# A change to a kernel

A Trainium2 kernel in raw Bass. Each change is traced through the code before it is run; then its result is given, and at the end why.

## The inputs

From the reference program:

~~~python
kernel_name = 'mk_dlrm_tower_d1_rec_r8_147a77'
~~~

The reference program's inputs, by name, type and shape:

~~~text
dense_ctx: float32 [512, 16]
ids: int32 [512, 16]
tbl_0: float32 [1250, 256]
tbl_1: float32 [1250, 256]
tbl_2: float32 [12500, 256]
tbl_3: float32 [1000, 256]
tbl_4: float32 [12500, 256]
tbl_5: float32 [1250, 256]
tbl_6: float32 [12500, 256]
tbl_7: float32 [1000, 256]
tbl_8: float32 [1250, 256]
tbl_9: float32 [1250, 256]
tbl_10: float32 [1250, 256]
tbl_11: float32 [12500, 256]
tbl_12: float32 [12500, 256]
tbl_13: float32 [1250, 256]
tbl_14: float32 [12500, 256]
tbl_15: float32 [12500, 256]
W_top1: float32 [64, 512]
b_top1: float32 [512]
W_top2: float32 [512, 256]
b_top2: float32 [256]
W_top3: float32 [256, 1]
L0_rec_Ws: float32 [3, 16, 256]
L0_rec_bs: float32 [3, 16]
~~~

## The kernel

This version passes the check below. Lines that stand in the diff are not repeated here, as marked.

~~~python
from contextlib import ExitStack
import numpy as np
import concourse.bass as bass
from concourse import mybir
F32 = mybir.dt.float32
# ... lines 6 to 11 stand in the diff
NT = 4
UB = NT * GB
NU = B // UB
NV = 4
EH = 64
NC = E // EH
NQ = 2
HB = UB // NQ
HC = P
CB = 2
SB = NQ * CB
NJ = 4
TR = P // NJ
PAIRS = F * (F - 1) // 2
# ... lines 26 to 31 stand in the diff
KROWS = ROWS + F
VOCAB = [1250, 1250, 12500, 1000, 12500, 1250, 12500, 1000, 1250, 1250, 1250, 12500, 12500, 1250,
# ... lines 34 to 56 stand in the diff
def psum_done(piece):
    _, phase, c = piece
# ... lines 59 to 75 stand in the diff
    with ctx:
        def sb(name, shape, dt=F32):
            return ctx.enter_context(nc.sbuf_tensor(name, shape, dt))
        def pb(name, shape):
            return ctx.enter_context(nc.psum_tensor(name, shape, F32))
        def sem(name):
            return ctx.enter_context(nc.semaphore(name))
        ids_sb = sb("ids_sb", [P, B // GB], I32)
        vocab_sb = sb("vocab_sb", [P, 3])
        idf = sb("idf", [P, B // GB])
        idw = sb("idw", [P, B // GB])
        idx = sb("idx", [P, B // GB], I32)
        X = sb("X", [P, NV, NT, E])
        XT = sb("XT", [P, NV, NQ, NC, HC])
        PR = sb("PR", [P, 2, NQ, NC, GB, COLS])
# ... lines 91 to 98 stand in the diff
        sel_sb = sb("sel_sb", [P, 2 * NJ, TR])
        w0_sb = sb("w0_sb", [P, NC, TR])
        w1l_sb = sb("w1l_sb", [P, NC, TR])
        w2l_sb = sb("w2l_sb", [P, NC, TR])
        b0row_sb = sb("b0row_sb", [1, TR])
        minus_half = sb("minus_half", [1, CB * F])
        bias_sb = sb("bias_sb", [P, 3])
        floor_sb = sb("floor_sb", [P, 3])
        lifted_sb = sb("lifted_sb", [P, 3])
        bias2 = sb("bias2", [P, 1])
        w1_sb = sb("w1_sb", [KROWS, H1])
        b1_sb = sb("b1_sb", [P, HC1])
        w2_sb = sb("w2_sb", [P, HC1, H2])
        b2_sb = sb("b2_sb", [P, HC2])
        w3_sb = sb("w3_sb", [P, HC2])
        H = sb("H", [KROWS, B])
        h1 = sb("h1", [P, HC1, B])
        h2 = sb("h2", [P, HC2, B])
        y_sb = sb("y_sb", [1, B])
        T = pb("T", [P, 2, NQ, NC, HC])
        Y = pb("Y", [P, 2, 512])
# ... lines 120 to 125 stand in the diff
        ident_in = sem("ident_in")
        bias_in = sem("bias_in")
        spread_in = sem("spread_in")
        consts_in = sem("consts_in")
        weights_in = sem("weights_in")
        dense_in = sem("dense_in")
        index_ready = sem("index_ready")
        dve_step = sem("dve_step")
        bias2_ready = sem("bias2_ready")
        minus_half_ready = sem("minus_half_ready")
        gathered = [[sem(f"gathered{v}{q}") for q in range(NQ)] for v in range(NV)]
        transposed = sem("transposed")
        xt_ready = sem("xt_ready")
        squared = sem("squared")
        dve_products = sem("dve_products")
        pool_products = sem("pool_products")
        u_ready = sem("u_ready")
        u_read = sem("u_read")
        y_ready = sem("y_ready")
        z0_ready = sem("z0_ready")
        mask_ready = sem("mask_ready")
        zx_ready = sem("zx_ready")
        zb_ready = sem("zb_ready")
# ... lines 149 to 157 stand in the diff
                eng.wait_ge(s, value)
        def halves_filled(n):
            return NQ * (n + 1)
        def dve_done(n, h=NQ - 1):
# ... lines 162 to 205 stand in the diff
            k, phase, c = piece
            if phase in (SELECT, OUTPUT):
                return H[0:ROWS, samples(k)] if phase == SELECT else y_sb[:, samples(k)]
            return (h1 if phase == HIDDEN1 else h2)[:, c, samples(k)]
        def piece_bias(piece):
            _, phase, c = piece
            return (b1_sb if phase == HIDDEN1 else b2_sb)[:, c:c + 1]
        block = ctx.enter_context(nc.Block())
        @block.sync
        def _(sp):
            sp.dma_start(ids_sb[:], ids).then_inc(ids_in, 16)
            sp.dma_start(ident_sb[:], ident).then_inc(ident_in, 16)
            sp.dma_start(bias_sb[:], bias).then_inc(bias_in, 16)
            for tile, src in ((w1l_sb, w1l), (w2l_sb, w2l), (w0_sb, w0), (mask_g_sb, mask_g),
                              (b0row_sb, b0row)):
                sp.dma_start(tile[:], src).then_inc(consts_in, 16)
            sp.wait_ge(xt_ready, 1)
            sp.dma_start(spread_sb[:], spread).then_inc(spread_in, 16)
            sp.wait_ge(xt_ready, 2 * NQ)
            for tile, src in ((sel_sb, sel), (w1_sb, w1), (b1_sb, b1), (w2_sb, w2), (b2_sb, b2),
# ... lines 226 to 232 stand in the diff
        def multiply(eng, pr, x0, x1, rect):
            h, f0, f1 = rect
            first = FIRST_PAIR[h]
            pr = pr[:, :, first:first + F // 2 * h].rearrange("q n (k f g) -> q n k f g", f=h, g=h)
            if (f0, f1) == (0, h):
                pr = pr.rearrange("q n k f g -> q n k (f g)")
            else:
                pr = pr[:, :, 0, f0:f1, :]
            x0 = x0.rearrange("q (n f x) -> q n f x", f=2 * h, x=1)[:, :, f0:f1, :]
            x1 = x1.rearrange("q (n x g) -> q n x g", g=2 * h, x=1)[:, :, :, h:2 * h]
            shape = [P, x0.shape[1], f1 - f0, h]
            return eng.tensor_tensor(pr, x0.broadcast_to(shape), x1.broadcast_to(shape), ALU.mult)
        def views(n, qs):
            if len(qs) == NQ:
                return (PR[:, n % 2, :, :, :, :].rearrange("q h c b s -> q (h c b) s"),
                        T[:, n % 2, :, :, :].rearrange("q h c n -> q (h c n)"),
                        XT[:, n % NV, :, :, :].rearrange("q h c n -> q (h c n)"))
            h = qs[0]
            return (PR[:, n % 2, h, :, :, :].rearrange("q c b s -> q (c b) s"),
                    T[:, n % 2, h, :, :].rearrange("q c n -> q (c n)"),
                    XT[:, n % NV, h, :, :].rearrange("q c n -> q (c n)"))
        @block.gpsimd
        def _(pool):
            def gather(n):
                wait(pool, transposed, halves_filled(n - NV))
                for g in range(NT):
                    pool.indirect_dma_start(
                        out=X[:, n % NV, g, :], out_offset=None, in_=table,
                        in_offset=bass.IndirectOffsetOnAxis(
                            ap=idx[:, NT * n + g:NT * n + g + 1], axis=0),
                    ).then_inc(gathered[n % NV][g // 2], 16)
            pool.wait_ge(index_ready, 1)
            gather(0)
            pool.wait_ge(index_ready, 2)
            gather(1)
            gather(2)
            for n in range(1, NU):
                wait(pool, y_ready, 2 * (n - 1))
                for qs in ([[0], [1]] if n == NU - 1 else [[0, 1]]):
                    pool.wait_ge(xt_ready, NQ * n + qs[-1] + 1)
                    pr, _, x = views(n, qs)
# ... lines 274 to 279 stand in the diff
                act.wait_ge(transposed, NQ * n + qs[-1] + 1)
                wait(act, dve_products, dve_done(n - NV))
                wait(act, pool_products, pool_done(n - NV))
                wait(act, u_ready, n - NV + 1)
                _, t, x = views(n, qs)
                act.activation(x, t, ACT.Copy).then_inc(xt_ready, len(qs))
            def square(n):
                wait(act, y_ready, 2 * (n - 1))
                act.wait_ge(xt_ready, halves_filled(n))
                pr, _, x = views(n, (0, 1))
                act.activation(pr[:, :, PAIRS:COLS], x.rearrange("q (n f) -> q n f", f=F), ACT.Square,
                               scale=ROOT_HALF).then_inc(squared, 1)
            def read_u(n):
                act.wait_ge(u_ready, n + 1)
                at = n * P
                act.activation(U[:, at:at + 3 * P].rearrange("q (k w) -> q k w", k=2)[:, :, 0:SB * F],
                               YD[:, 0:P].rearrange("q (k w) -> q k w", k=2), ACT.Copy)\
                    .then_inc(u_read, 1)
            def sum_y(n, h):
                act.wait_ge(y_ready, 2 * n + h + 1)
                for b in range(CB):
                    y = Y[:, h, b * COLS:(b + 1) * COLS]
                    k = CB * h + b
# ... lines 303 to 315 stand in the diff
                act.wait_ge(mlp_psum[k], psum_done(bank_done(piece)))
                if phase in (SELECT, OUTPUT):
                    ins = act.activation(piece_sbuf(piece), piece_psum(piece), ACT.Copy)
                else:
                    ins = act.activation(piece_sbuf(piece), piece_psum(piece), ACT.Relu,
                                         bias=piece_bias(piece))
                ins.then_inc(mlp_sbuf[k], 1)
            act.dma_start(vocab_sb[:], vocab).then_inc(vocab_in, 16)
            fill(0, (0,))
# ... lines 325 to 336 stand in the diff
                if n >= 1:
                    sum_y(n - 1, 0)
# ... lines 339 to 371 stand in the diff
            def link(ins):
                chain[0] += 1
                ins.then_inc(dve_step, 1)
                dve.wait_ge(dve_step, chain[0])
            dve.wait_ge(ids_in, 16)
            dve.wait_ge(vocab_in, 16)
            for cols in (slice(0, NT), slice(NT, B // GB)):
                link(dve.tensor_scalar(idw[:, cols], ids_sb[:, cols], 0.0, vocab_sb[:, 0:1], ALU.is_lt,
                                       ALU.mult))
                link(dve.scalar_tensor_tensor(out=idf[:, cols], in0=idw[:, cols],
                                              scalar=vocab_sb[:, 1:2], in1=ids_sb[:, cols],
                                              op0=ALU.add, op1=ALU.add))
                dve.tensor_scalar(idx[:, cols], idf[:, cols], vocab_sb[:, 1:2], vocab_sb[:, 2:3],
                                  ALU.max, ALU.min).then_inc(index_ready, 1)
            dve.memset(minus_half[:], -0.5).then_inc(minus_half_ready, 1)
            link(dve.memset(zz[:, 0, SB:2 * SB], 0.0))
            dve.wait_ge(bias_in, 16)
            dve.tensor_scalar(bias2[:], bias_sb[:, 0:1], 2.0, None, ALU.mult)\
# ... lines 390 to 433 stand in the diff
            for n in range(NU):
                wait(dve, y_ready, 2 * (n - 1))
                left = [(8, pool_rows(n), 8)] if pool_rows(n) < 8 else []
                if n == 0:
                    for q in range(NQ):
                        dve.wait_ge(xt_ready, q + 1)
                        for rect in [(4, 0, 4)] + left + [(2, 0, 2), (1, 0, 1)]:
                            last = products(n, [q], rect)
                    last.then_inc(dve_products, 1)
                elif n < NU - 1:
                    dve.wait_ge(xt_ready, halves_filled(n))
                    for rect in left:
                        products(n, [0, 1], rect)
# ... lines 447 to 492 stand in the diff
                wait(pe, xt_ready, halves_filled(n - 2))
                wait(pe, dve_products, dve_done(n - 2))
                for h in range(NQ):
                    pe.wait_ge(gathered[n % NV][h], 32 * (n // NV + 1))
                    for c in range(NC):
                        last = pe.transpose(
                            T[:, n % 2, h, c, :],
                            X[:, n % NV, 2 * h:2 * h + 2, :].rearrange("q g (e c) -> q c (g e)", c=NC)
                            [:, c, :], ident_sb[:])
                    last.then_inc(transposed, 1)
# ... lines 503 to 509 stand in the diff
                    wait_sbuf(pe, done)
                for piece in MLP_STEPS.get(n, []):
                    tower(piece)
                for l, w in enumerate((w1l_sb, w2l_sb)):
                    for c in range(NC):
                        for j in range(NJ):
                            last = pe.matmul(
                                YD[TR * j:TR * j + TR, SB * F * l:SB * F * (l + 1)], w[:, c, :],
                                XT[:, n % NV, :, c, CB * F * j:CB * F * (j + 1)],
                                start=c == 0, stop=c == NC - 1)
                last.then_inc(u_ready, 1)
            def contract(n, h):
                pe.wait_ge(dve_products, dve_done(n, h))
                wait(pe, pool_products, pool_done(n, h))
                pe.wait_ge(squared, n + 1)
                wait(pe, z0_ready, 2 * (n - 1) + h + 1)
                for c in range(NC):
                    for j in range(NJ):
                        pe.matmul(
                            Y[TR * j:TR * j + TR, h, 0:YC], w0_sb[:, c, :],
                            PR[:, n % 2, h, c, CB * j:CB * (j + 1), :].rearrange("q b s -> q (b s)"),
                            start=c == 0, stop=False)
                for j in range(NJ):
                    out_d = Y[TR * j:TR * j + TR, h, 0:YC].rearrange("q (b s) -> q b s", b=CB)
                    last = pe.matmul(out_d[:, :, PAIRS:COLS], b0row_sb[:],
# ... lines 535 to 560 stand in the diff
                        last = pe.matmul(to[:, :, 4 * h + j, :], sel_sb[:, 2 * j + h, :],
                                         src.rearrange("q n (d b) -> q n d b", b=CB),
                                         start=True, stop=True)
                return last
            def tower(piece):
                k, phase, c = piece
                to = piece_psum(piece)
# ... lines 568 to 574 stand in the diff
                elif phase == HIDDEN2:
                    for q in range(HC1):
                        wait_sbuf(pe, (k, HIDDEN1, q))
                        last = pe.matmul(to, w2_sb[:, q, c * P:(c + 1) * P], h1[:, q, cols],
                                         start=q == 0, stop=q == HC1 - 1)
                else:
                    for q in range(HC2):
                        wait_sbuf(pe, (k, HIDDEN2, q))
                        last = pe.matmul(to, w3_sb[:, q:q + 1], h2[:, q, cols], start=q == 0,
                                         stop=q == HC2 - 1)
                last.then_inc(mlp_psum[k], 1)
            pe.wait_ge(ident_in, 16)
            transpose(0)
            pe.wait_ge(consts_in, 16 * 5)
            pe.wait_ge(minus_half_ready, 1)
            transpose(1)
            for n in range(NU):
                if n >= 1:
                    contract(n - 1, 0)
                if n == 1:
                    pe.matmul(mask_g_ps, ident_sb[:], mask_g_sb[:], start=True, stop=True)\
                        .then_inc(mask_ready, 1)
                if n == 2:
                    pe.wait_ge(spread_in, 16)
                if n >= 2:
                    spread_rows(n - 2)
                if n >= 1:
# ... lines 602 to 634 stand in the diff
    p = np.arange(P)
    first = np.concatenate([[0], np.cumsum(VOCAB)[:-1]])
    vocab = np.stack([np.tile(v, GB) for v in (np.array(VOCAB), first, first + np.array(VOCAB) - 1)],
                     axis=1).astype(f32)
    def stationary(l):
        w = np.zeros((2, EH, NC, 2, F), f32)
        for h in range(2):
            w[h, :, :, h, :] = a["L0_rec_Ws"][l].T.reshape(EH, NC, F)
        return w.reshape(P, NC, TR)
    group = p // F
    sel = np.zeros((P, 2 * NJ, TR), f32)
    sel[p, group, p % F] = 1
    bs = a["L0_rec_bs"]
    w1 = np.zeros((KROWS, H1), f32)
    for l in range(3):
        w1[TR * l:TR * l + F] = a["W_top1"][F * l:F * l + F]
    w1[ROWS:] = a["W_top1"][3 * F:]
    return {
        "table": np.concatenate([a[f"tbl_{f}"] for f in range(F)], axis=0),
        "ids": a["ids"].reshape(B // GB, P).T, "vocab": vocab,
        "ident": np.eye(P, dtype=f32),
        "mask_g": (p[:, None] % F == np.arange(F)).astype(f32),
        "spread": (group[:, None] == group[None, :]).astype(f32),
        "sel": sel,
        "w0": stationary(0), "w1l": stationary(1), "w2l": stationary(2),
        "b0row": np.tile(bs[0], 2)[None, :],
        "bias": np.stack([np.tile(b, P // F) for b in bs], axis=1),
        "w1": w1, "b1": a["b_top1"].reshape(H1 // P, P).T,
        "w2": a["W_top2"].reshape(H1 // P, P, H2).transpose(1, 0, 2),
        "b2": a["b_top2"].reshape(H2 // P, P).T,
        "w3": a["W_top3"].reshape(H2 // P, P).T,
        "dense": a["dense_ctx"].T,
    }
def kernel(**inputs):
    import concourse.bacc as bacc
    from concourse.bass_utils import run_bass_kernel_spmd
    nc = bacc.Bacc("TRN2", target_bir_lowering=False, num_devices=1)
    arrays, args = {}, {}
    for name, v in layout(inputs).items():
        v = np.ascontiguousarray(v)
        arrays[f"in_{name}"] = v
        args[name] = nc.dram_tensor(f"in_{name}", v.shape, mybir.dt.from_np(v.dtype),
                                    kind="ExternalInput").ap()
    out = nc.dram_tensor("out_0", (1, B), F32, kind="ExternalOutput").ap()
    build(nc, out=out, **args)
    r = run_bass_kernel_spmd(nc, [arrays], core_ids=[0])
    return r.results[0]["out_0"].reshape(B, 1)
~~~

## The check

Each version is built for the chip and then run in the instruction-level simulator with its race detector on. The run must end, and the outputs must be finite and agree with the reference within bounds. A version can fail by a data race, a semaphore race, a deadlock, NaN or inf, wrong values, a read of memory that it has not written, or a refusal by the build. The simulator fills memory that was never written with NaN and refuses most reads of bytes that still belong to an earlier tile.

## Change 1, to the kernel above

~~~diff
--- before.py
+++ after.py
@@ -6,6 +6,7 @@
 I32 = mybir.dt.int32
 ACT = mybir.ActivationFunctionType
 ALU = mybir.AluOpType
+AX = mybir.AxisListType
 B, F, E = 512, 16, 256
 P = 128
 GB = P // F
@@ -26,6 +27,7 @@
 COLS = PAIRS + F
 YC = CB * COLS
 NS = NU + 1
+NPR = 3
 H1, H2 = 512, 256
 HC1, HC2 = H1 // P, H2 // P
 ROWS = 96
@@ -34,23 +36,30 @@
          12500, 12500]
 FIRST_PAIR = {8: 0, 4: 64, 2: 96, 1: 112}
 ROOT_HALF = float(np.sqrt(np.float32(0.5)))
-POOL_ROWS = {0: 0, NU - 2: 6, NU - 1: 6}
-TAIL_SHARE = {(NU - 2, 0): 2, (NU - 1, 0): 2, (NU, 1): 2}
-CU = 4
-CW = CU * UB
+POOL_ROWS = {0: 0, NU - 2: 6, NU - 1: 7}
+STAGES = [(s, l) for s in range(NU + 1) for l in range(2) if 0 <= s - l < NU]
+SPREADS = [tuple(h for h in STAGES if h[0] == s) for s in range(NU - 1)] + [(h,) for h in STAGES[-3:]]
+FOLDS = [((NU - 3, 1), (0, SB)), ((NU - 2, 1), (0, SB)), ((NU - 1, 1), (2, SB))]
+DVE_SUMS = [(NU - 1, 0), (NU, 1)]
+ACT_SUMS = [h for h in STAGES if (h, (0, SB)) not in FOLDS and h != (NU - 4, 1)]
+ACT_SUMS.insert(ACT_SUMS.index((NU - 3, 0)) + 1, (NU - 4, 1))
+DVE_BLOCKS = 2
+CHUNKS = [(0, 3), (3, 3), (6, 3), (9, 4), (13, 3)]
+LAST = len(CHUNKS) - 1
 SELECT, HIDDEN1, HIDDEN2, OUTPUT = range(4)
 FIRST_PIECE = (0, 1, 1 + HC1, 1 + HC1 + HC2)
-DVE_PIECES = [(2, HIDDEN1, 0), (2, HIDDEN1, 1), (3, HIDDEN1, 1), (3, HIDDEN1, 3), (3, HIDDEN2, 1)]
+DVE_PIECES = [(3, HIDDEN2, 0), (3, HIDDEN2, 1), (LAST, HIDDEN1, 1), (LAST, HIDDEN1, 3), (LAST, HIDDEN2, 1)]
+def layer_pieces(k, phase):
+    return [(k, phase, c) for c in range((1, HC1, HC2, 1)[phase])]
 MLP_STEPS = {
-    7: [(0, SELECT, 0)],
-    8: [(0, HIDDEN1, 0), (0, HIDDEN1, 1), (0, HIDDEN1, 2)],
-    9: [(0, HIDDEN1, 3)],
-    10: [(0, HIDDEN2, 0)],
-    11: [(0, HIDDEN2, 1), (1, SELECT, 0)],
-    12: [(1, HIDDEN1, 0), (1, HIDDEN1, 1), (1, HIDDEN1, 2)],
-    13: [(1, HIDDEN1, 3), (0, OUTPUT, 0)],
-    14: [(1, HIDDEN2, 0)],
-    15: [(1, HIDDEN2, 1), (2, SELECT, 0)],
+    6: layer_pieces(0, SELECT),
+    7: layer_pieces(0, HIDDEN1),
+    8: layer_pieces(0, HIDDEN2),
+    9: layer_pieces(0, OUTPUT) + layer_pieces(1, SELECT),
+    10: layer_pieces(1, HIDDEN1),
+    11: layer_pieces(1, HIDDEN2),
+    12: layer_pieces(1, OUTPUT) + layer_pieces(2, SELECT),
+    13: layer_pieces(2, HIDDEN1),
 }
 def pool_rows(n):
     return POOL_ROWS.get(n, 4)
@@ -59,17 +68,8 @@
     return FIRST_PIECE[phase] + c + 1
 def sbuf_done(piece):
     k, phase, c = piece
-    of = [(k, p, q) for p, n in enumerate((1, HC1, HC2, 1)) for q in range(n)]
+    of = sum((layer_pieces(k, p) for p in range(4)), [])
     return sum((q in DVE_PIECES) == (piece in DVE_PIECES) for q in of[:of.index(piece) + 1])
-def halves_of(s):
-    return [l for l in range(2) if 0 <= s - l < NU]
-def halves_before(s):
-    return sum(len(halves_of(k)) for k in range(s))
-def act_share(s, l):
-    return TAIL_SHARE.get((s, l), SB)
-STAGES = [(s, l) for s in range(NS) for l in halves_of(s)]
-ACT_SUMS = STAGES[:-4] + [(NU - 1, 0), (NU - 2, 1), (NU - 1, 1), (NU, 1)]
-OUTERS = STAGES
 def build(nc, table, ids, vocab, ident, mask_g, spread, sel, w0, w1l, w2l, b0row, bias,
           w1, b1, w2, b2, w3, dense, out):
     ctx = ExitStack()
@@ -91,8 +91,8 @@
         U = sb("U", [P, (NS + 2) * 2 * SB * F])
         zz = sb("zz", [P, NS + 1, 2 * SB])
         z2 = sb("z2", [P, NU, SB])
-        zx = sb("zx", [P, 2 * SB, F])
-        prod = sb("prod", [P, 2, 2 * SB, F, F])
+        zx = sb("zx", [P, 3 * SB, F])
+        prod = sb("prod", [P, NPR, 2 * SB, F, F])
         ident_sb = sb("ident_sb", [P, P])
         mask_g_sb = sb("mask_g_sb", [P, F])
         spread_sb = sb("spread_sb", [P, P])
@@ -120,6 +120,7 @@
         YD = pb("YD", [P, 512])
         ZB = pb("ZB", [P, 512])
         zb = ZB[:, 0:2 * SB * F].rearrange("q (b g) -> q b g", g=F)
+        zb_last = Y[:, 0, 0:SB * F].rearrange("q (b g) -> q b g", g=F)
         mask_g_ps = ZB[:, P:P + F]
         ids_in = sem("ids_in")
         vocab_in = sem("vocab_in")
@@ -149,9 +150,12 @@
         prod_ready = sem("prod_ready")
         act_summed = sem("act_summed")
         dve_summed = sem("dve_summed")
-        mlp_psum = [sem(f"mlp_psum{k}") for k in range(NU // CU)]
-        mlp_sbuf = [sem(f"mlp_sbuf{k}") for k in range(NU // CU)]
-        mlp_dve = [sem(f"mlp_dve{k}") for k in range(NU // CU)]
+        pool_step = sem("pool_step")
+        folded = sem("folded")
+        fold_summed = sem("fold_summed")
+        mlp_psum = [sem(f"mlp_psum{k}") for k in range(len(CHUNKS))]
+        mlp_sbuf = [sem(f"mlp_sbuf{k}") for k in range(len(CHUNKS))]
+        mlp_dve = [sem(f"mlp_dve{k}") for k in range(len(CHUNKS))]
         stored = sem("stored")
         def wait(eng, s, value):
             if value > 0:
@@ -162,44 +166,59 @@
             return n + 1 if n < NU - 1 else NU + h
         def pool_done(n, h=NQ - 1):
             return n if n < NU - 1 else NU - 1 + h
-        def stage_blocks(s):
-            ls = halves_of(s)
-            return SB * ls[0], SB * (ls[-1] + 1)
-        def outer_done(s, l):
-            return OUTERS.index((s, l)) + 1
-        def act_done(s, l):
-            return ACT_SUMS.index((s, l)) + 1
-        def dve_sums_done(s, l):
-            return sum(act_share(*k) < SB for k in STAGES[:STAGES.index((s, l)) + 1])
+        def blocks(halves):
+            return SB * halves[0][1], SB * (halves[-1][1] + 1)
+        def spread_of(half):
+            return [k for k, halves in enumerate(SPREADS) if half in halves][0]
+        def zx_of(halves):
+            b0, b1 = blocks(halves)
+            return zx[:, 2 * SB:3 * SB, :] if halves[0][0] == NU else zx[:, b0:b1, :]
+        def zb_of(halves):
+            b0, b1 = blocks(halves)
+            return zb_last if halves[0][0] == NU else zb[:, b0:b1, :]
+        def outer_done(half):
+            return STAGES.index(half) + 1
+        def wait_sums(eng, half):
+            if half in ACT_SUMS:
+                eng.wait_ge(act_summed, ACT_SUMS.index(half) + 1)
+            if half in DVE_SUMS:
+                eng.wait_ge(dve_summed, DVE_SUMS.index(half) + 1)
+            for k, (h, _) in enumerate(FOLDS):
+                if h == half:
+                    eng.wait_ge(fold_summed, k + 1)
+        def sum_to(half):
+            s, l = half
+            return zz[:, s + 1, SB:2 * SB] if l == 0 else z2[:, s - 1, :]
         def stage_u(s):
             return U[:, s * P:(s + 1) * P].rearrange("q (b f) -> q b f", f=F)
         def samples(k):
-            return slice(k * CW, (k + 1) * CW)
+            u0, nu = CHUNKS[k]
+            return slice(u0 * UB, (u0 + nu) * UB)
+        def width(k):
+            return CHUNKS[k][1] * UB
         T_bank = [[T[:, p, q, :, :].rearrange("q c n -> q (c n)") for q in range(NQ)]
                   for p in range(2)]
-        def slot(k):
-            return YD[:, P + CW * k:P + CW * (k + 1)]
         def piece_psum(piece):
             k, phase, c = piece
-            if k < 2 and (k, phase) != (1, OUTPUT) or (k, phase) == (2, SELECT):
-                pieces = [q for q in MLP_STEPS.values() if piece in q][0]
-                tile = slot(pieces.index(piece))
-            elif k == 1:
-                tile = slot(2)
-            elif k == 2:
-                tile = {HIDDEN1: T_bank[0][c // 2][:, CW * (c % 2):CW * (c % 2 + 1)],
-                        HIDDEN2: T_bank[1][c % 2][:, 0:CW],
-                        OUTPUT: slot(1)}[phase]
+            w = width(k)
+            step = [q for q in MLP_STEPS.values() if piece in q]
+            if step:
+                at = P + w * step[0].index(piece)
+                tile = YD[:, at:at + w]
+            elif phase == SELECT:
+                tile = YD[:, P:P + w] if k < LAST else YD[:, 2 * P:2 * P + w]
+            elif phase == HIDDEN1 and k < LAST:
+                tile = T_bank[1][c // 2][:, w * (c % 2):w * (c % 2 + 1)]
+            elif phase == HIDDEN1:
+                tile = (Y[:, 0, 0:w], Y[:, 1, 0:w], T_bank[1][0][:, 0:w], T_bank[1][1][:, 0:w])[c]
+            elif phase == HIDDEN2:
+                tile = T_bank[0][c][:, 0:w]
             else:
-                tile = {SELECT: slot(0),
-                        HIDDEN1: (Y[:, 0, 0:CW], Y[:, 1, 0:CW], T_bank[0][0][:, 0:CW],
-                                  T_bank[0][1][:, 0:CW])[c],
-                        HIDDEN2: T_bank[1][c % 2][:, 0:CW],
-                        OUTPUT: Y[:, 0, 0:CW]}[phase]
+                tile = Y[:, 0, 0:w] if k == LAST else YD[:, 3 * P:3 * P + w]
             return tile[0:ROWS, :] if phase == SELECT else tile[0:1, :] if phase == OUTPUT else tile
         def bank_done(piece):
             k, phase, c = piece
-            return (k, phase, c // 2 * 2 + 1) if (k, phase) == (2, HIDDEN1) else piece
+            return (k, phase, c // 2 * 2 + 1) if (k, phase) == (LAST - 1, HIDDEN1) else piece
         def wait_sbuf(eng, piece):
             eng.wait_ge((mlp_dve if piece in DVE_PIECES else mlp_sbuf)[piece[0]], sbuf_done(piece))
         def piece_sbuf(piece):
@@ -226,7 +245,7 @@
                               (w3_sb, w3)):
                 sp.dma_start(tile[:], src).then_inc(weights_in, 16)
             sp.dma_start(H[ROWS:KROWS, :], dense).then_inc(dense_in, 16)
-            for k in range(NU // CU):
+            for k in range(len(CHUNKS)):
                 wait_sbuf(sp, (k, OUTPUT, 0))
             sp.dma_start(out, y_sb[:]).then_inc(stored, 16)
             sp.wait_ge(stored, 16)
@@ -274,6 +293,21 @@
                     multiply(nc.gpsimd, pr, x, x, (8, 0, pool_rows(n))).then_inc(pool_products, 1)
                 if n < NU - 2:
                     gather(n + 2)
+            pool.wait_ge(bias_in, 16)
+            step = 0
+            for (s, l), (b0, b1) in FOLDS:
+                pool.wait_ge(prod_ready, outer_done((s, l)))
+                q = prod[:, s % NPR, SB * l + b0:SB * l + b1, :, :].rearrange("q b f g -> q b (f g)")
+                pool.tensor_scalar(q, q, bias_sb[:, l + 1:l + 2], 0.0, ALU.add, ALU.max)\
+                    .then_inc(pool_step, 1)
+                step += 1
+                pool.wait_ge(pool_step, step)
+                pool.tensor_tensor(q[:, :, 0:P], q[:, :, 0:P], q[:, :, P:2 * P], ALU.add)\
+                    .then_inc(pool_step, 1)
+                step += 1
+                pool.wait_ge(pool_step, step)
+                pool.tensor_tensor(q[:, :, 0:P // 2], q[:, :, 0:P // 2], q[:, :, P // 2:P], ALU.add)\
+                    .then_inc(folded, 1)
         @block.scalar
         def _(act):
             def fill(n, qs=(0, 1)):
@@ -303,13 +337,15 @@
                     last = act.activation(y, y, ACT.Relu, bias=bias2[:], scale=2.0,
                                           accum_out=zz[:, n, k:k + 1])
                 last.then_inc(z0_ready, 1)
-            def sum_prod(s, l, blocks=None):
-                act.wait_ge(prod_ready, outer_done(s, l))
-                for b in blocks or range(act_share(s, l)):
-                    q = prod[:, s % 2, SB * l + b, :, :]
-                    to = zz[:, s + 1, SB + b:SB + b + 1] if l == 0 else z2[:, s - 1, b:b + 1]
-                    last = act.activation(q, q, ACT.Relu, bias=bias_sb[:, l + 1:l + 2], accum_out=to)
-                if b == act_share(s, l) - 1:
+            def sum_prod(half, part=None):
+                s, l = half
+                mine = range(SB - DVE_BLOCKS if half in DVE_SUMS or half == (NU - 1, 1) else SB)
+                act.wait_ge(prod_ready, outer_done(half))
+                for b in part or mine:
+                    q = prod[:, s % NPR, SB * l + b, :, :]
+                    last = act.activation(q, q, ACT.Relu, bias=bias_sb[:, l + 1:l + 2],
+                                          accum_out=sum_to(half)[:, b:b + 1])
+                if b == mine[-1]:
                     last.then_inc(act_summed, 1)
             def evacuate(piece):
                 k, phase, c = piece
@@ -325,12 +361,12 @@
             fill(0, (1,))
             act.wait_ge(bias_in, 16)
             act.wait_ge(bias2_ready, 1)
-            for n in range(NU):
+            for n in range(NU - 1):
                 if n == 0:
                     fill(1)
                 if n >= 1:
                     read_u(n - 1)
-                if n == 8:
+                if n == 7:
                     act.wait_ge(weights_in, 16 * 6)
                 for piece in MLP_STEPS.get(n - 1, []):
                     evacuate(piece)
@@ -339,33 +375,38 @@
                 square(n)
                 if n >= 1:
                     sum_y(n - 1, 1)
-                if 1 <= n < NU - 1:
+                if n >= 1:
                     fill(n + 1)
-                if n >= 2:
-                    for l in halves_of(n - 2):
-                        sum_prod(n - 2, l)
+                for half in STAGES:
+                    if half[0] == n - 2 and half != (NU - 4, 1):
+                        sum_prod(half)
+            square(NU - 1)
+            read_u(NU - 2)
+            sum_y(NU - 2, 0)
+            sum_prod((NU - 3, 0))
+            sum_y(NU - 2, 1)
+            sum_prod((NU - 4, 1))
+            sum_y(NU - 1, 0)
+            sum_prod((NU - 2, 0), [0, 1])
+            sum_y(NU - 1, 1)
+            sum_prod((NU - 2, 0), [2])
             read_u(NU - 1)
-            for piece in MLP_STEPS[NU - 1]:
+            sum_prod((NU - 2, 0), [3])
+            evacuate((3, SELECT, 0))
+            sum_prod((NU - 1, 0))
+            evacuate((2, HIDDEN2, 0))
+            for piece in layer_pieces(3, HIDDEN1):
                 evacuate(piece)
-            sum_y(NU - 1, 0)
-            sum_prod(NU - 2, 0)
-            sum_y(NU - 1, 1)
-            evacuate((2, HIDDEN1, 2))
-            evacuate((2, HIDDEN1, 3))
-            sum_prod(NU - 2, 1, [0, 1])
-            sum_prod(NU - 1, 0)
-            sum_prod(NU - 2, 1, [2, 3])
-            evacuate((1, OUTPUT, 0))
-            sum_prod(NU - 1, 1)
-            sum_prod(NU, 1)
-            evacuate((3, SELECT, 0))
-            evacuate((2, HIDDEN2, 0))
             evacuate((2, HIDDEN2, 1))
-            evacuate((3, HIDDEN1, 0))
-            evacuate((3, HIDDEN1, 2))
             evacuate((2, OUTPUT, 0))
-            evacuate((3, HIDDEN2, 0))
+            sum_prod((NU - 1, 1))
+            sum_prod((NU, 1))
+            evacuate((LAST, SELECT, 0))
+            evacuate((LAST, HIDDEN1, 0))
+            evacuate((LAST, HIDDEN1, 2))
             evacuate((3, OUTPUT, 0))
+            evacuate((LAST, HIDDEN2, 0))
+            evacuate((LAST, OUTPUT, 0))
         @block.vector
         def _(dve):
             chain = [0]
@@ -390,44 +431,51 @@
                 .then_inc(bias2_ready, 1)
             link(dve.tensor_scalar(floor_sb[:], bias_sb[:], -1.0, None, ALU.mult))
             link(dve.tensor_scalar(lifted_sb[:], bias_sb[:], float(F * F), None, ALU.mult))
-            def wait_sums(s, l):
-                dve.wait_ge(act_summed, act_done(s, l))
-                wait(dve, dve_summed, dve_sums_done(s, l))
-            def spread_z(s):
-                b0, b1 = stage_blocks(s)
-                if s < NU:
+            def spread_z(halves):
+                s = halves[0][0]
+                b0, b1 = blocks(halves)
+                nb = b1 - b0
+                if (s, 0) in halves:
                     dve.wait_ge(z0_ready, 2 * (s + 1))
-                if s >= 1:
-                    wait_sums(s - 1, 0)
-                wait(dve, zb_ready, s)
-                nb = b1 - b0
+                if (s, 1) in halves:
+                    wait_sums(dve, (s - 1, 0))
+                wait(dve, zb_ready, SPREADS.index(halves))
                 dve.tensor_tensor(
-                    zx[:, b0:b1, :],
+                    zx_of(halves),
                     zz[:, s, b0:b1].rearrange("q (b x) -> q b x", x=1).broadcast_to([P, nb, F]),
                     mask_g_ps.rearrange("q (x g) -> q x g", x=1).broadcast_to([P, nb, F]),
                     ALU.mult).then_inc(zx_ready, 1)
-            def outer(s, ls):
-                if s >= 2:
-                    for l in halves_of(s - 2):
-                        wait_sums(s - 2, l)
-                dve.wait_ge(zb_ready, s + 1)
+            def outer(halves):
+                s = halves[0][0]
+                b0, b1 = blocks(halves)
+                nb = b1 - b0
+                for half in STAGES:
+                    if half[0] == s - NPR:
+                        wait_sums(dve, half)
+                dve.wait_ge(zb_ready, spread_of(halves[0]) + 1)
                 dve.wait_ge(u_read, min(s + 1, NU))
-                b0, b1 = SB * ls[0], SB * (ls[-1] + 1)
-                nb = b1 - b0
+                spread_b0 = blocks(SPREADS[spread_of(halves[0])])[0]
+                z = zb_of(SPREADS[spread_of(halves[0])])[:, b0 - spread_b0:b1 - spread_b0, :]
                 dve.tensor_tensor(
-                    prod[:, s % 2, b0:b1, :, :],
+                    prod[:, s % NPR, b0:b1, :, :],
                     stage_u(s)[:, b0:b1, :].rearrange("q b (f x) -> q b f x", x=1)
                     .broadcast_to([P, nb, F, F]),
-                    zb[:, b0:b1, :].rearrange("q b (x g) -> q b x g", x=1)
-                    .broadcast_to([P, nb, F, F]), ALU.mult).then_inc(prod_ready, len(ls))
-            def sum_prod(s, l):
-                dve.wait_ge(prod_ready, outer_done(s, l))
-                for b in range(act_share(s, l), SB):
-                    q = prod[:, s % 2, SB * l + b, :, :].rearrange("q f g -> q (f g)")
-                    to = zz[:, s + 1, SB + b:SB + b + 1] if l == 0 else z2[:, s - 1, b:b + 1]
+                    z.rearrange("q b (x g) -> q b x g", x=1)
+                    .broadcast_to([P, nb, F, F]), ALU.mult).then_inc(prod_ready, len(halves))
+            def sum_prod(half):
+                s, l = half
+                dve.wait_ge(prod_ready, outer_done(half))
+                for b in range(SB - DVE_BLOCKS, SB):
+                    q = prod[:, s % NPR, SB * l + b, :, :].rearrange("q f g -> q (f g)")
                     last = dve.tensor_scalar(q, q, floor_sb[:, l + 1:l + 2], lifted_sb[:, l + 1:l + 2],
-                                             ALU.max, ALU.add, accum_out=to)
+                                             ALU.max, ALU.add, accum_out=sum_to(half)[:, b:b + 1])
                 last.then_inc(dve_summed, 1)
+            def sum_fold(k):
+                (s, l), (b0, b1) = FOLDS[k]
+                dve.wait_ge(folded, k + 1)
+                q = prod[:, s % NPR, SB * l + b0:SB * l + b1, :, :].rearrange("q b f g -> q b (f g)")
+                dve.tensor_reduce(sum_to((s, l))[:, b0:b1], q[:, :, 0:P // 2], axis=AX.X, op=ALU.add)\
+                    .then_inc(fold_summed, 1)
             def products(n, qs, rect):
                 pr, t, x = views(n, qs)
                 return multiply(nc.vector, pr, t, x, rect)
@@ -447,46 +495,49 @@
                     if n == 2:
                         dve.wait_ge(mask_ready, 1)
                     if n >= 2:
-                        spread_z(n - 2)
+                        spread_z(SPREADS[n - 2])
                     products(n, [0, 1], (4, 0, 4))
                     if n >= 2:
-                        outer(n - 2, halves_of(n - 2))
+                        outer(SPREADS[n - 2])
                     products(n, [0, 1], (2, 0, 2))
                     products(n, [0, 1], (1, 0, 1)).then_inc(dve_products, 1)
                 else:
                     dve.wait_ge(xt_ready, halves_filled(n))
-                    for rect in left + [(4, 0, 4), (2, 0, 2)]:
+                    for rect in left + [(4, 0, 4)]:
                         products(n, [0], rect)
+                    spread_z(SPREADS[n - 2])
+                    products(n, [0], (2, 0, 2))
                     products(n, [0], (1, 0, 1)).then_inc(dve_products, 1)
-                    spread_z(n - 2)
-                    products(n, [1], (4, 0, 4))
-                    outer(n - 2, halves_of(n - 2))
-                    for rect in left + [(2, 0, 2)]:
+                    outer([(n - 2, 0)])
+                    outer([(n - 2, 1)])
+                    for rect in left + [(4, 0, 4)]:
                         products(n, [1], rect)
+                    spread_z(SPREADS[n - 1])
+                    products(n, [1], (2, 0, 2))
                     products(n, [1], (1, 0, 1)).then_inc(dve_products, 1)
             def evacuate(piece):
                 dve.wait_ge(mlp_psum[piece[0]], psum_done(bank_done(piece)))
                 dve.tensor_scalar(piece_sbuf(piece), piece_psum(piece), piece_bias(piece), 0.0,
                                   ALU.add, ALU.max).then_inc(mlp_dve[piece[0]], 1)
-            s = NU - 2
-            spread_z(s)
-            outer(s, [0])
-            outer(s, [1])
-            sum_prod(s, 0)
-            s = NU - 1
-            spread_z(s)
+            outer([(NU - 2, 0)])
+            outer([(NU - 2, 1)])
+            sum_fold(0)
+            spread_z(SPREADS[NU - 1])
+            outer([(NU - 1, 0)])
+            spread_z(SPREADS[NU])
+            sum_prod((NU - 1, 0))
+            spread_z(SPREADS[NU + 1])
+            outer([(NU - 1, 1)])
+            outer([(NU, 1)])
+            sum_prod((NU, 1))
+            sum_fold(1)
+            sum_fold(2)
             dve.wait_ge(weights_in, 16 * 6)
-            evacuate((2, HIDDEN1, 0))
-            evacuate((2, HIDDEN1, 1))
-            outer(s, [0])
-            sum_prod(s, 0)
-            spread_z(NU)
-            outer(s, [1])
-            outer(NU, [1])
-            sum_prod(NU, 1)
-            evacuate((3, HIDDEN1, 1))
-            evacuate((3, HIDDEN1, 3))
+            evacuate((3, HIDDEN2, 0))
+            evacuate((LAST, HIDDEN1, 1))
+            evacuate((LAST, HIDDEN1, 3))
             evacuate((3, HIDDEN2, 1))
+            evacuate((LAST, HIDDEN2, 1))
         @block.tensor
         def _(pe):
             def transpose(n):
@@ -503,7 +554,7 @@
             def layer_u(n):
                 pe.wait_ge(xt_ready, halves_filled(n))
                 wait(pe, u_read, n)
-                if n == 7:
+                if n == 6:
                     pe.wait_ge(weights_in, 16 * 6)
                     pe.wait_ge(dense_in, 16)
                 for done in MLP_STEPS.get(n - 1, []):
@@ -535,26 +586,28 @@
                                      minus_half[:].rearrange("q (b f) -> q b f", b=CB),
                                      start=False, stop=True)
                 last.then_inc(y_ready, 1)
-            def spread_rows(s):
-                b0, b1 = stage_blocks(s)
-                pe.wait_ge(zx_ready, s + 1)
-                if s >= 1:
-                    pe.wait_ge(prod_ready, outer_done(s - 1, halves_of(s - 1)[-1]))
-                pe.matmul(zb[:, b0:b1, :], spread_sb[:], zx[:, b0:b1, :], start=True, stop=True)\
+            def spread_rows(k):
+                halves = SPREADS[k]
+                pe.wait_ge(zx_ready, k + 1)
+                if halves[0][0] == NU:
+                    pe.wait_ge(z0_ready, 2 * NU)
+                elif k >= 1:
+                    pe.wait_ge(prod_ready, outer_done(SPREADS[k - 1][-1]))
+                pe.matmul(zb_of(halves), spread_sb[:], zx_of(halves), start=True, stop=True)\
                     .then_inc(zb_ready, 1)
-            def wait_sums(s, l):
-                pe.wait_ge(act_summed, act_done(s, l))
-                wait(pe, dve_summed, dve_sums_done(s, l))
             def select(k, l, n0, n1):
                 if l == 0:
                     pe.wait_ge(z0_ready, 2 * n1)
                 elif l == 1:
-                    wait_sums(n1 - 1, 0)
+                    wait_sums(pe, (n1 - 1, 0))
                 else:
-                    wait_sums(n1, 1)
+                    for half in STAGES:
+                        if half[1] == 1 and max(n0, n1 - 4) < half[0] <= n1:
+                            wait_sums(pe, half)
                 src = (zz[:, n0:n1, 0:SB], zz[:, n0 + 1:n1 + 1, SB:2 * SB], z2[:, n0:n1, :])[l]
                 to = piece_psum((k, SELECT, 0))
-                to = to[TR * l:TR * (l + 1), (n0 - CU * k) * UB:(n1 - CU * k) * UB]\
+                u0 = CHUNKS[k][0]
+                to = to[TR * l:TR * (l + 1), (n0 - u0) * UB:(n1 - u0) * UB]\
                     .rearrange("q (m s b) -> q m s b", s=UB // (NQ * CB), b=CB)
                 for j in range(NJ):
                     for h in range(2):
@@ -568,7 +621,7 @@
                 cols = samples(k)
                 if phase == SELECT:
                     for l in range(3):
-                        last = select(k, l, CU * k, CU * (k + 1))
+                        last = select(k, l, CHUNKS[k][0], sum(CHUNKS[k]))
                 elif phase == HIDDEN1:
                     wait_sbuf(pe, (k, SELECT, 0))
                     last = pe.matmul(to, w1_sb[:, c * P:(c + 1) * P], H[:, cols], start=True, stop=True)
@@ -602,33 +655,37 @@
                     contract(n - 1, 1)
                 if 1 <= n < NU - 1:
                     transpose(n + 1)
-                layer_u(n)
+                if n < NU - 1:
+                    layer_u(n)
             contract(NU - 1, 0)
             spread_rows(NU - 2)
             contract(NU - 1, 1)
-            for done in MLP_STEPS[NU - 1]:
-                wait_sbuf(pe, done)
+            layer_u(NU - 1)
+            spread_rows(NU - 1)
             pe.wait_ge(u_read, NU)
-            for c in range(HC1):
-                tower((2, HIDDEN1, c))
-            tower((1, OUTPUT, 0))
-            spread_rows(NU - 1)
-            wait_sbuf(pe, (1, OUTPUT, 0))
-            select(3, 0, 3 * CU, NU)
-            select(3, 1, 3 * CU, NU - 1)
-            select(3, 2, 3 * CU, NU - 2)
+            tower((3, SELECT, 0))
             tower((2, HIDDEN2, 0))
             spread_rows(NU)
+            for piece in layer_pieces(3, HIDDEN1):
+                tower(piece)
+            spread_rows(NU + 1)
             tower((2, HIDDEN2, 1))
-            select(3, 1, NU - 1, NU)
-            select(3, 2, NU - 2, NU).then_inc(mlp_psum[3], 1)
-            for c in range(HC1):
-                tower((3, HIDDEN1, c))
             tower((2, OUTPUT, 0))
-            for c in range(HC2):
-                tower((3, HIDDEN2, c))
             wait_sbuf(pe, (2, OUTPUT, 0))
+            u0 = CHUNKS[LAST][0]
+            select(LAST, 0, u0, NU)
+            select(LAST, 1, u0, NU)
+            select(LAST, 2, u0, NU - 2)
+            tower((3, HIDDEN2, 0))
+            select(LAST, 2, NU - 2, NU).then_inc(mlp_psum[LAST], 1)
+            for piece in layer_pieces(LAST, HIDDEN1):
+                tower(piece)
+            tower((3, HIDDEN2, 1))
+            for piece in layer_pieces(LAST, HIDDEN2):
+                wait_sbuf(pe, (3, HIDDEN2, piece[2]))
+                tower(piece)
             tower((3, OUTPUT, 0))
+            tower((LAST, OUTPUT, 0))
 def layout(inputs):
     f32 = np.float32
     a = {k: np.asarray(v) for k, v in inputs.items()}
~~~

### Trace

1. Hunks in order.
 - Constants: adds `AX`, `NPR = 3`, `SPREADS`, `FOLDS`, `DVE_SUMS` and `CHUNKS` and redefines `STAGES` and `ACT_SUMS`; `POOL_ROWS[15]` goes from 6 to 7; `MLP_STEPS` covers 6 to 13.
 - SBUF and PSUM: `zx` to 12 blocks, `prod` to three slots, `zb_last` in Y bank 0.
 - Semaphores: `pool_step`, `folded`, `fold_summed`; the `mlp_*` lists go from 4 to 5.
 - Helpers: `blocks`, `zx_of`, `zb_of`, `wait_sums`, `sum_to`, a new `piece_psum`.
 - SP waits for five outputs.
 - Pool: three folds after its products.
 - ACT: loop to n=14, then a new tail.
 - DVE: spreads and outers by half, `sum_fold`, a new tail.
 - PE: `layer_u(15)` moved behind `contract(15,1)`, three late spreads, new tail.

2. Sizes. NU=16, SB=4, F=16. `prod` takes 3·8·256·4 = 24,576 B per partition. With PR 69,632, X and XT 16,384 each, U 9,728, h1 8,192 and the rest, the total is near 165 KB of about 208 KiB. PSUM: T 4 banks, Y 2, YD 1, ZB 1; `zb_last` is a view.

3. Counts. STAGES has 32 entries: (0,0), two for each s from 1 to 15, and (16,1). `outer_done(s,0)` = 2s and `outer_done(s,1)` = 2s+1 for s from 1 to 15; (16,1) gives 32. SPREADS has 15 entries by stage (the first holds (0,0) alone, the others join two halves), then (15,0), (15,1), (16,1) at 15, 16, 17. ACT_SUMS: up to (12,0) is 24, then (13,0)=25, (12,1)=26, (14,0)=27, (15,0)=28, (15,1)=29, (16,1)=30. The ACT code issues exactly that order: the loop ends with (12,0) at n=14, and the tail follows the list. The split `sum_prod((NU - 2, 0), [0, 1])`, `[2]`, `[3]` increments only when `b == mine[-1]` (3). The counts agree.

4. MLP pieces. Values in `mlp_psum` are SELECT 1, H1 2 to 5, H2 6 and 7, OUTPUT 8. The PE issues every chunk in that order. For k=3, DVE writes H2,0 and H2,1 as 1, 2, and ACT writes SELECT 1, H1 2 to 5, OUTPUT 6. For LAST, DVE writes H1,1, H1,3, H2,1 as 1, 2, 3, and ACT writes SELECT, H1,0, H1,2, H2,0, OUTPUT as 1 to 5. Both issue orders match `sbuf_done`.

5. YD bank in the loop. Width is 96, so four pieces end at 128+384 = 512, inside the bank. Could ACT evacuate piece 0 while the PE writes piece 1 there? ACT runs `read_u(n - 1)` first, whose `u_ready` follows all pieces of that step, and `layer_u(n)` waits on `u_read` and the evacuations. Closed. Weights: PE waits at n=6, ACT at n=7 before H1 evacuation at n=8.

6. Select inputs. Step 6 needs (1,1) to (3,1); stage 3 is summed by ACT at n=5. Step 9 needs up to (6,1), at ACT n=8; step 12 up to (9,1), at n=11. For k=3, `max(9, 9) < s <= 13` gives (10,1) to (13,1), the last by `fold_summed` 1. LAST first part: (14,1), `fold_summed` 2. LAST second part: (15,1) and (16,1), with `act_summed` 30, `dve_summed` 2, `fold_summed` 3. The rows of `z2` are s-1, so every column read is covered.

7. `prod` reuse. `outer` for s waits on both halves of s-3. Stage 13 (slot 1) waits on 10; 14 (slot 2) on 11; 15 (slot 0) on 12, including (12,1) at 26. Stage 16 writes blocks 4 to 7 of slot 1 and waits on (13,0) and on (13,1) by `fold_summed` 1. Does that cover Pool's accesses? `sum_fold(0)` waits on `folded`, incremented by Pool's third operation, itself behind `pool_step` waits. Covered.

8. Pool folds. Operands are all SBUF, legal for GpSimd; `bias_in` is waited on. relu(q+bias) over 256, folded to 128, then 64, then reduced over the innermost axis into `[P,4]` or `[P,2]`. The Trainium skill's GPSIMD Engine Reference warns that consecutive Pool instructions are no barrier between cores; each dependent pair here has a `pool_step` wait. Fold 2 takes blocks 6 and 7 of (15,1), ACT takes 4 and 5: disjoint and complete. `pool_rows(15)=7` leaves DVE rect `(8, 7, 8)`, one row, and `left` issues it for both halves.

9. DVE n=15. `spread_z(SPREADS[13])` needs z0 28, (12,0) and zb 13, all produced by n=14 work. `outer([(13,0)])` needs zb 14; the PE reaches `spread_rows(13)` after `contract(14,0)`, needing dve_products 15, already given. `spread_z(SPREADS[14])` needs z0 30 and act 25; ACT needs y_ready 29 and 30, and prod 26, from the first outer. The PE gives both contracts of 14 without unit 15's products. No cycle.

10. Tail, DVE against PE and ACT. `outer(14,·)` needs zb 15, behind `contract(15,0)`, dve_products 16: given. `spread_z(15)` needs z0 32, from y_ready 32; dve_products 17 is given before the tail. `outer(15,0)` needs zb 16 and u_read 16; `layer_u(15)` precedes `spread_rows(15)`, and ACT's `read_u(15)` needs u_ready 16 and, earlier on ACT, y_ready 32 and prod 28. `spread_z(16)` needs act 27, issued next on ACT. PE `tower((3, SELECT, 0))` needs fold_summed 1, which DVE issues before those. `spread_rows(16)` needs zx 17 and prod 30. `spread_z(17)` needs act 28, dve 1 and zb 17; ACT gets prod 30 and k=3's select. `spread_rows(17)` needs zx 18, with only H1 of k=3 before it. All advance.

11. PSUM bank conflicts. The Trainium skill's PSUM page says two engines on one bank and quadrant collide. `mask_g_ps` lies in ZB. Could DVE read it while the PE writes `zb`? `spread_z` waits for zb_ready equal to its own index, and the next ZB matmul waits on its zx_ready. Outer reads are fenced by the `prod_ready` wait: 29 for spread 15, 30 for 16. Spread 17 writes Y bank 0 after z0 32, so `sum_y(15,0)` has finished.

12. View offsets. For (15,1), `zb_of` is `zb[:,4:8]` with relative 0:4; for (13,1) it is relative 4:8 of the joint view; for (16,1), `zb_last` 0:4. `zx[:,8:12]` is written from `zz[:,16,4:8]`, filled by (15,0) on ACT and DVE and awaited on both semaphores.

13. Late banks. T0 and T1 are free after dve_products 17, which the PE awaited. (3,H1) pairs share T1 banks; `bank_done` waits for the odd piece. (3,H2,0) replaces (2,H2,0), evacuated before (2,OUTPUT). LAST H1 in Y0 follows dve_summed 2, hence the `zb_last` read; its T1 banks follow the wait on (3,H1). LAST H2 carries `wait_sbuf(pe, (3, HIDDEN2, piece[2]))`. YD: (2,OUTPUT) is evacuated before LAST's selects, and (3,OUTPUT) comes after SELECT's evacuation. LAST OUTPUT in Y0 follows the H1,0 evacuation.

14. End order. The PE issues LAST H1, (3,H2,1), LAST H2, (3,OUTPUT), LAST OUTPUT. DVE's H1,1, H1,3, (3,H2,1), H2,1 and ACT's H1,0, H1,2, (3,OUTPUT), H2,0 each wait only on PE work that does not need their later entries. SP then sees all five outputs.

15. Weighing. No fault followed from any step. The riskiest new access is `outer([(NU, 1)])`: it reuses slot 1 after Pool's fold and reads Y bank 0. It is closed by `wait_sums(dve, half)` with fold_summed 1 and by the zb_ready 18 wait; the bank's later overwrite is closed by the wait on (16,1) in `select`. The forecast is that the version passes; the residual risk lies in omitted lines.

Verdict before the run: it passes the check (chance of passing: 88 in 100).

### Result

The version passed the check.

## Why change 1 passed

A near version failed with a data race:

~~~text
PsumBankConflict: PSUM bank conflict (core 0): PE WRITE(T) and the earlier DVE READ(T) both use PSUM bank 0, partitions 0-31, and nothing orders them: the earlier instruction is DVE instruction #129 and engine PE is only synchronized with DVE instructions through #128.
[cut]
~~~

From that version to this one:

~~~diff
--- before.py
+++ after.py
@@ -683,4 +683,5 @@
             tower((3, HIDDEN2, 1))
             for piece in layer_pieces(LAST, HIDDEN2):
+                wait_sbuf(pe, (3, HIDDEN2, piece[2]))
                 tower(piece)
             tower((3, OUTPUT, 0))
~~~

The tightest reuse is PSUM bank 0. `piece_psum` gives every HIDDEN2 piece that is not in `MLP_STEPS` (chunks 2, 3 and LAST) `T_bank[0][c][:, 0:w]`, so `(LAST, HIDDEN2, 0)` overwrites the tile of `(3, HIDDEN2, 0)`. That earlier tile is read by DVE in `evacuate((3, HIDDEN2, 0))`.

The first matmul of `tower((LAST, HIDDEN2, 0))` waits only for `(LAST, HIDDEN1, 0)`, which ACT evacuates. The DVE wait for `(LAST, HIDDEN1, 1)` comes only before the second matmul. The PE's latest DVE wait before that point is then `fold_summed` 3, from `sum_fold(2)`, the instruction just before the evacuation.

This matches the near version's message: PE WRITE(T) in bank 0, DVE #129 unordered, PE synchronized through #128. Likely #129 is `evacuate((3, HIDDEN2, 0))` and #128 is `sum_fold(2)`.

The added `wait_sbuf(pe, (3, HIDDEN2, piece[2]))` asks for `mlp_dve[3]` 1 when c is 0 and 2 when c is 1. The second matters too: DVE evacuates `(3, HIDDEN2, 1)` after `(LAST, HIDDEN1, 3)`, so the HIDDEN1 waits do not cover it (the c=1 case alone is not run).

The deciding rule, that two engines' accesses to one bank and quadrant need an order, comes from the message and the PSUM page of the Trainium skill. The simulator pass does not establish behaviour on a chip.

The trace in hindsight. The forecast was right. Step 13 decided it: it names the LAST HIDDEN2 tiles and quotes the `wait_sbuf` line that the near version lacks. It does not spell out that the first matmul is otherwise fenced only by an ACT evacuation. Step 15 ranks `outer([(NU, 1)])` as riskiest instead; its closing waits hold, but the near run shows the bank 0 reuse as a place that does break. The result settles, for the simulator, the residual doubt about omitted lines in step 15.

To carry over. When MLP chunks reuse a PSUM bank and evacuations are split between ACT and DVE, check that the first matmul into the bank waits for the engine that read the old tile, since waits placed before later matmuls of the group come too late.
